# A change to a kernel

A Trainium2 kernel in Tile for eight cores. Each change is traced through the code before it is run; then its result is given, and at the end why.

## The inputs

From the reference program:

~~~python
kernel_name = 'mk_hybrid_d1_jaxref_r8_0c0990'
~~~

The reference program's inputs, by name, type and shape, before any split over the cores:

~~~text
L0_attn_a_x: bfloat16 [32, 256, 128]
L0_attn_a_Wq: bfloat16 [128, 128]
L0_attn_a_bq: bfloat16 [128]
L0_attn_a_Wk: bfloat16 [128, 16]
L0_attn_a_bk: bfloat16 [16]
L0_attn_a_Wv: bfloat16 [128, 16]
L0_attn_a_bv: bfloat16 [16]
L0_attn_a_Wo: bfloat16 [128, 128]
L0_attn_a_bo: bfloat16 [128]
L0_attn_b_Wqkv: bfloat16 [384, 128]
L0_attn_b_Wproj: bfloat16 [128, 128]
L0_attn_b_bproj: bfloat16 [128]
L0_ffn_W_exp: bfloat16 [128, 512]
L0_ffn_b_exp: bfloat16 [512]
L0_ffn_up_weights: bfloat16 [9, 256, 2, 2]
L0_ffn_up_bias: bfloat16 [512]
L0_ffn_down_weights: bfloat16 [9, 256, 2, 2]
L0_ffn_W_con: bfloat16 [512, 128]
L0_ffn_b_con: bfloat16 [128]
L0_ffn_down_bias: bfloat16 [128]
~~~

## The kernel

This version passes the check below.

~~~python
import numpy as np
import ml_dtypes
import concourse.bass as bass
from contextlib import ExitStack
from concourse import mybir
from concourse.libnrt import PhysicalAddress, get_dma_mask_from_physical, logical_to_physical_core_id
BF = mybir.dt.bfloat16
F32 = mybir.dt.float32
ACT = mybir.ActivationFunctionType
ALU = mybir.AluOpType
AX = mybir.AxisListType
NB = 4
T = 256
NTOK = NB * T
NEG = -1.0e30
SHIFT = 24.0
OK_LO, OK_HI = 1.0e-30, 1.0e30
LN_EPS = 1e-5
ATT_EPS = 1e-6
def input_shard_spec():
    return {"L0_attn_a_x": (("core_a", "core_b", "hbm"), None, None)}
def _consts():
    p = np.arange(128)
    cols = {}
    cols["I"] = np.eye(128)
    cols["C"] = np.eye(128) - 1.0 / 128
    cols["I4"] = (p[:, None] % 32 == p[None, :] % 32).astype(np.float64)
    ta = p % 32
    ua = np.arange(64)
    ok = (ua[None, :] >= ta[:, None]) & (ua[None, :] < ta[:, None] + 32)
    ma = np.where(ok, -SHIFT / 4, NEG)
    cols["MA"] = np.concatenate([ma, ma], axis=1)
    bm = (p[:, None] // 8 == p[None, :] // 8).astype(np.float64)
    cols["BM"] = np.concatenate([bm, bm], axis=1)
    perm = np.zeros((128, 128))
    for r in range(4):
        for j in range(4):
            for d in range(8):
                perm[(4 * r + j) * 8 + d, j * 32 + r * 8 + d] = 1.0
    cols["PERM"] = perm
    val = np.ones((128, 4))
    val[0:16, 0] = 0.0
    val[112:128, 3] = 0.0
    cols["VAL"] = val
    cols["OD"] = np.full((128, 1), 1.0 / 128)
    cols["AV"] = np.full((128, 128), 1.0 / 128)
    offs, arrs, o = {}, [], 0
    for k, a in cols.items():
        offs[k] = (o, a.shape[1])
        o += a.shape[1]
        arrs.append(a)
    return offs, np.concatenate(arrs, axis=1).astype(ml_dtypes.bfloat16)
def _rep():
    r = np.zeros((64, 7, 2, 128))
    for st in range(7):
        s = 1 << st
        for q in range(128):
            r[q % s, st, (q >> st) & 1, q] = 1.0
    return r.astype(ml_dtypes.bfloat16)
def mk(ap, dims, off=0):
    return bass.AP(ap.tensor, ap.offset + off, [list(ap.ap[0])] + [list(d) for d in dims])
def kernel(tc, ins, outs):
    nc = tc.nc
    g = lambda n: ins["L0_" + n][(slice(None),) * len(ins["L0_" + n].shape)]
    x_in = g("attn_a_x")
    out = outs[0][:, :, :]
    V, S, P, PE, SP = nc.vector, nc.scalar, nc.gpsimd, nc.tensor, nc.sync
    pid = nc.partition_id()
    offs, carr = _consts()
    ctab = nc.inline_tensor(carr, name="ctab")
    zer = nc.inline_tensor(np.zeros((1, 3584), ml_dtypes.bfloat16), name="zer")
    def run(gens):
        live = [[ge, d] for ge, d in gens]
        while live:
            for it in list(live):
                if it[1] > 0:
                    it[1] -= 1
                    continue
                try:
                    next(it[0])
                except StopIteration:
                    live.remove(it)
    def two(ge):
        for i, _ in enumerate(ge):
            if i % 2:
                yield
    with ExitStack() as es:
        cp = es.enter_context(tc.sbuf_pool(name="cp", bufs=1))
        wk = es.enter_context(tc.sbuf_pool(name="wk", bufs=4))
        psA = es.enter_context(tc.psum_pool(name="psA", bufs=4))
        psB = es.enter_context(tc.psum_pool(name="psB", bufs=4))
        def bank():
            return psB.tile([128, 512], F32, name="bank")
        def bankb():
            return psB.tile([128, 1024], BF, name="bank")
        def sbank():
            return psA.tile([128, 512], F32, name="sbank")
        mm = PE.matmul
        bs = ExitStack()
        bs.enter_context(tc.block(schedule_with_timeline_sim=True))
        xt = cp.tile([128, NB, 2, 128], BF, name="xt")
        xf = x_in.rearrange("b (p t) d -> p b t d", t=2)
        cst = cp.tile([128, carr.shape[1]], BF, name="cst")
        wq = cp.tile([128, 128], BF, name="wq")
        wkv = cp.tile([128, 32], BF, name="wkv")
        wo = cp.tile([128, 128], BF, name="wo")
        wqkv = cp.tile([128, 3, 128], BF, name="wqkv")
        wpr = cp.tile([128, 128], BF, name="wpr")
        wex = cp.tile([128, 512], BF, name="wex")
        wcn = cp.tile([128, 4, 128], BF, name="wcn")
        rowq = cp.tile([1, 4, 128], BF, name="rowq")
        rowk = cp.tile([1, 128], BF, name="rowk")
        rowo = cp.tile([1, 128], BF, name="rowo")
        rowp = cp.tile([1, 128], BF, name="rowp")
        row2 = cp.tile([2, 128], BF, name="row2")
        rowf = cp.tile([8, 128], BF, name="rowf")
        bvb = cp.tile([128, 16], BF, name="bvb")
        ones = cp.tile([2, 512], BF, name="ones")
        mhalf = cp.tile([128, 2], F32, name="mhalf")
        P.memset(mhalf[:], -0.5)
        S.preload_act_table_set("natural_log_exp_and_others")
        V.memset(rowq[:], 0.0)
        V.memset(rowk[:], 0.0)
        V.memset(ones[:], 1.0)
        one_row = ones[0:1, :]
        onesf = cp.tile([128, 512], BF, name="onesf")
        V.memset(onesf[:], 1.0)
        def warm(n):
            w = bank()
            for _ in range(n):
                mm(w[:], lhsT=onesf[:, 0:128], rhs=onesf[:], start=True, stop=True)
        warm(14)
        SP.dma_start(out=xt[:, 0], in_=xf[:, 0])
        S.dma_start(out=wq[:], in_=g("attn_a_Wq")[:, :])
        SP.dma_start(out=cst[:], in_=ctab[:])
        S.dma_start(out=wkv[:, 0:16], in_=g("attn_a_Wk")[:, :])
        SP.dma_start(out=xt[:, 1:4], in_=xf[:, 1:4])
        S.dma_start(out=wkv[:, 16:32], in_=g("attn_a_Wv")[:, :])
        bq = g("attn_a_bq")
        SP.dma_start(out=rowq[:].rearrange("o j (r s) -> o j r s", r=4)[:, :, :, 0:8],
                     in_=bq[:].rearrange("(r j d) -> j r d", r=4, j=4).unsqueeze(0))
        bk = g("attn_a_bk")
        for e in range(2):
            SP.dma_start(out=rowk[:].rearrange("o (g e s) -> o g e s", g=2, e=2)[:, :, e, 0:8],
                         in_=bk[:].rearrange("(g d) -> g d", g=2).unsqueeze(0))
        SP.dma_start(out=bvb[:], in_=g("attn_a_bv")[:].unsqueeze(0).to_broadcast([128, 16]))
        SP.dma_start(out=wo[:], in_=g("attn_a_Wo")[:, :])
        SP.dma_start(out=rowo[:], in_=g("attn_a_bo")[:].unsqueeze(0))
        def cn(name, rows=slice(0, 128)):
            o, n = offs[name]
            return cst[rows, o:o + n]
        I, C, I4, MA, BM, PERM, VAL, OD, AV = (cn(k) for k in
            ("I", "C", "I4", "MA", "BM", "PERM", "VAL", "OD", "AV"))
        rep = cp.tile([64, 7, 2, 128], BF, name="rep")
        SP.dma_start(out=rep[:], in_=nc.inline_tensor(_rep(), name="reptab")[:, :, :, :])
        tabs = {}
        for nm in ("up", "down"):
            w = g("ffn_%s_weights" % nm)
            for st in range(6, -1, -1):
                nb, s = 256 >> st, 1 << st
                t = cp.tile([s, nb, 4], BF, name="tab_%s%d" % (nm, st))
                SP.dma_start(out=t[:], in_=w[st].rearrange("(n s) i j -> s n (i j)", s=s))
                tabs[nm, st] = t
            v7 = cp.tile([128, 2, 4], BF, name="v7_" + nm)
            v8 = cp.tile([128, 2, 4], BF, name="v8_" + nm)
            SP.dma_start(out=v7[:], in_=w[7].rearrange("(n s) i j -> s n (i j)", s=128))
            SP.dma_start(out=v8[:], in_=w[8].rearrange("(n s) i j -> s n (i j)", s=128))
            tabs[nm, 7], tabs[nm, 8] = v7, v8
            if nm == "up":
                SP.dma_start(out=wex[:], in_=g("ffn_W_exp")[:, :])
        SP.dma_start(out=wcn[:], in_=g("ffn_W_con")[:, :].rearrange("(c p) d -> p c d", p=128))
        SP.dma_start(out=rowf[0:4, :], in_=g("ffn_b_exp")[:].rearrange("(c p) -> c p", p=128))
        SP.dma_start(out=rowf[4:8, :], in_=g("ffn_up_bias")[:].rearrange("(c p) -> c p", p=128))
        SP.dma_start(out=row2[0:1, :], in_=g("ffn_b_con")[:].unsqueeze(0))
        SP.dma_start(out=row2[1:2, :], in_=g("ffn_down_bias")[:].unsqueeze(0))
        SP.dma_start(out=rowp[:], in_=g("attn_b_bproj")[:].unsqueeze(0))
        SP.dma_start(out=wqkv[:], in_=g("attn_b_Wqkv")[:, :].rearrange("(k e) c -> e k c", e=128))
        SP.dma_start(out=wpr[:], in_=g("attn_b_Wproj")[:, :])
        xnt = cp.tile([128, NB, 2, 128], BF, name="xnt")
        mv = cp.tile([128, NB, 2, 2], F32, name="mv")
        rs1 = cp.tile([128, NB, 2], F32, name="rs1")
        def ln1(b):
            for t in range(2):
                st = wk.tile([128, 6], F32, name="bst")
                V.bn_stats(out=st[:], in_=xt[:, b, t, :])
                V.bn_aggr(out=mv[:, b, t, :], in_=st[:])
            V.tensor_scalar(out=rs1[:, b, :], in0=mv[:, b, :, 1], scalar1=LN_EPS, scalar2=None, op0=ALU.add)
            P.tensor_tensor(out=rs1[:, b, :], in0=rs1[:, b, :], in1=mhalf[:], op=ALU.pow)
        def ln1n(b):
            for t in range(2):
                V.tensor_scalar(out=xnt[:, b, t, :], in0=xt[:, b, t, :], scalar1=mv[:, b, t, 0:1],
                                scalar2=rs1[:, b, t:t + 1], op0=ALU.subtract, op1=ALU.mult)
        wqp = cp.tile([128, 4, 128], BF, name="wqp")
        wkp = cp.tile([128, 128], BF, name="wkp")
        Kp = [cp.tile([128, T + 32], BF, name="Kp%d" % b) for b in range(NB)]
        XN = [cp.tile([128, T + 32], BF, name="XN%d" % b) for b in range(NB)]
        V2 = [cp.tile([128, 4, 2, 18], BF, name="V2_%d" % b) for b in range(NB)]
        V.memset(wqp[:], 0.0)
        V.memset(wkp[:], 0.0)
        ln1(0)
        def presets(b):
            P.memset(mk(XN[b][:], [[T + 16, 2], [1, 16]]), 0.0)
            P.memset(mk(Kp[b][:], [[T + 16, 2], [1, 16]]), 0.0)
            P.memset(V2[b][:], 0.0)
            P.memset(mk(V2[b][0:64], [[18, 8]], 8), 1.0)
            P.memset(mk(V2[b][64:128], [[18, 8]], 17), 1.0)
        presets(0)
        V.tensor_copy(out=mk(wqp[:, 0, :], [[128, 4], [32, 4], [1, 8]]),
                      in_=mk(wq[:], [[8, 4], [32, 4], [1, 8]]))
        V.tensor_copy(out=mk(wkp[:], [[64, 2], [32, 2], [1, 8]]),
                      in_=mk(wkv[:], [[8, 2], [0, 2], [1, 8]]))
        ln1n(0)
        for b in range(1, NB):
            ln1(b)
            presets(b)
        bcolA = cp.tile([128, 8], F32, name="bcolA")
        bvm = cp.tile([128, 4, 16], BF, name="bvm")
        wop = cp.tile([128, 128], BF, name="wop")
        m1 = cp.tile([128, 1], F32, name="m1")
        P.memset(m1[:], -1.0)
        epsc = cp.tile([128, 1], F32, name="epsc")
        P.memset(epsc[:], ATT_EPS)
        epsl = cp.tile([128, 1], F32, name="epsl")
        P.memset(epsl[:], LN_EPS)
        mhalf4 = cp.tile([128, 4], F32, name="mhalf4")
        P.memset(mhalf4[:], -0.5)
        def setup_a():
            pb = bank()
            for k in range(4):
                mm(pb[:, k:k + 1], lhsT=rowq[:, k, :], rhs=one_row[:, 0:1], start=True, stop=True)
            mm(pb[:, 4:5], lhsT=rowk[:], rhs=one_row[:, 0:1], start=True, stop=True)
            mm(pb[:, 5:6], lhsT=rowo[:], rhs=one_row[:, 0:1], start=True, stop=True)
            V.tensor_copy(out=bcolA[:, 0:6], in_=pb[:, 0:6])
            V.tensor_tensor(out=bvm[:], in0=mk(bvb[:], [[0, 4], [1, 16]]), in1=mk(VAL, [[1, 4], [0, 16]]), op=ALU.mult)
        def setup_o():
            pb = bank()
            mm(pb[:, 0:128], lhsT=PERM, rhs=wo[:], start=True, stop=True)
            S.copy(out=wop[:], in_=pb[:, 0:128])
        def layernorm(xTb, xn_out, dve):
            p1 = bank()
            mm(p1[:, 0:T], lhsT=C, rhs=xTb, start=True, stop=True)
            sq = wk.tile([128, T], BF, name="sq")
            if dve:
                xc = wk.tile([128, T], BF, name="xc")
                V.tensor_copy(out=xc[:], in_=p1[:, 0:T])
                V.tensor_tensor(out=sq[:], in0=xc[:], in1=xc[:], op=ALU.mult)
            else:
                S.activation(out=sq[:], in_=p1[:, 0:T], func=ACT.Square)
            yield
            for t in range(2):
                mm(p1[:, T + t:T + t + 1], lhsT=sq[:, t * 128:(t + 1) * 128], rhs=OD, start=True, stop=True)
            vv = wk.tile([128, 2], F32, name="vv")
            V.tensor_scalar(out=vv[:], in0=p1[:, T:T + 2], scalar1=LN_EPS, scalar2=None, op0=ALU.add)
            rs = wk.tile([128, 2], BF, name="rs")
            P.tensor_tensor(out=rs[:], in0=vv[:], in1=mhalf[:], op=ALU.pow)
            yield
            yield
            p3 = bank()
            for t in range(2):
                mm(p3[:, t * 128:(t + 1) * 128], lhsT=mk(rs[:, t:t + 1], [[0, 128]]), rhs=I, start=True, stop=True)
            V.tensor_tensor(out=xn_out, in0=xTb, in1=p3[:, 0:T], op=ALU.mult)
            yield
        def keep_warm(n):
            if n:
                w = sbank()
                for _ in range(n):
                    mm(w[:, 0:T], lhsT=onesf[:, 0:128], rhs=onesf[:, 0:T], start=True, stop=True)
        def lnpair(xp, xn_out, on_act):
            p1 = bank()
            mm(p1[:], lhsT=C, rhs=xp, start=True, stop=True)
            if not on_act:
                keep_warm(6)
            sq = wk.tile([128, 512], BF, name="sq2")
            S.activation(out=sq[:], in_=p1[:], func=ACT.Square)
            yield
            p2 = bank()
            for t in range(4):
                mm(p2[:, t:t + 1], lhsT=sq[:, t * 128:(t + 1) * 128], rhs=OD, start=True, stop=True)
            rs = wk.tile([128, 4], BF, name="rs4")
            vv = wk.tile([128, 4], F32, name="vv4")
            if on_act:
                S.activation(out=vv[:], in_=p2[:, 0:4], func=ACT.Ln, bias=epsl[:])
                S.activation(out=rs[:], in_=vv[:], func=ACT.Exp, scale=-0.5)
            else:
                V.tensor_scalar(out=vv[:], in0=p2[:, 0:4], scalar1=LN_EPS, scalar2=None, op0=ALU.add)
                P.tensor_tensor(out=rs[:], in0=vv[:], in1=mhalf4[:], op=ALU.pow)
            yield
            if not on_act:
                keep_warm(6)
            p3 = bank()
            for h in range(2):
                for t in (2 * h, 2 * h + 1):
                    mm(p3[:, t * 128:(t + 1) * 128], lhsT=mk(rs[:, t:t + 1], [[0, 128]]), rhs=I, start=True, stop=True)
                V.tensor_tensor(out=xn_out[:, h * T:(h + 1) * T], in0=xp[:, h * T:(h + 1) * T], in1=p3[:, h * T:(h + 1) * T],
                                op=ALU.mult)
            yield
        def four(name):
            t = cp.tile([128, NB, T], BF, name=name)
            return t, [t[:, b, :] for b in range(NB)]
        (_, x1), (x2a, x2), (x3a, x3) = four("x1"), four("x2"), four("x3")
        (xn1, xn1b), (xn2, xn2b), (xn3, xn3b) = four("xn1"), four("xn2"), four("xn3")
        yo = cp.tile([128, NB, 2, 128], BF, name="yo")
        rall = cp.tile([128, NB, 32], F32, name="rall")
        mine = cp.tile([1, 1], F32, name="mine")
        fall = cp.tile([1, 8, 1], F32, name="fall")
        flag = cp.tile([1, 1], mybir.dt.int32, name="flag")
        def check():
            rf = rall[:].rearrange("p b n -> p (b n)")
            cl = cp.tile([128, NB * 32], F32, name="cl")
            V.tensor_scalar(out=cl[:], in0=rf, scalar1=OK_LO, scalar2=OK_HI, op0=ALU.max, op1=ALU.min)
            eq = cp.tile([128, NB * 32], BF, name="eq")
            V.tensor_tensor(out=eq[:], in0=cl[:], in1=rf, op=ALU.is_equal)
            pc = bank()
            mm(pc[0:1, 0:NB * 32], lhsT=onesf[:, 0:1], rhs=eq[:], start=True, stop=True)
            ct = cp.tile([1, 1], F32, name="ct")
            V.tensor_reduce(out=ct[:], in_=pc[0:1, 0:NB * 32], axis=AX.X, op=ALU.min)
            V.tensor_scalar(out=mine[:], in0=ct[:], scalar1=127.5, scalar2=None, op0=ALU.is_lt)
        def attn_a(b, slow=False):
            if b and not slow:
                ln1n(b)
            pb = bank()
            for t in range(2):
                mm(mk(pb[:], [[2, 128]], t), lhsT=xnt[:, b, t, :], rhs=I, start=True, stop=True)
            xn = XN[b][:, 16:16 + T]
            S.copy(out=xn, in_=pb[:, 0:T])
            if b == 0 and not slow:
                setup_a()
            yield
            Q = wk.tile([128, 1024], BF, name="Q")
            for h in range(2):
                pq = bank()
                for j in range(2):
                    mm(pq[:, j * T:(j + 1) * T], lhsT=wqp[:, 2 * h + j, :], rhs=xn, start=True, stop=True)
                if h == 0:
                    V.tensor_tensor(out=mk(Q[:], [[32, 2], [128, 8], [1, 32]], 64 * h),
                                    in0=mk(pq[:], [[T, 2], [32, 8], [1, 32]]),
                                    in1=mk(bcolA[:, 2 * h:2 * h + 1], [[1, 2], [0, 8], [0, 32]]), op=ALU.add)
                else:
                    for j in range(2):
                        S.activation(out=mk(Q[:], [[128, 8], [1, 32]], 64 * h + 32 * j),
                                     in_=mk(pq[:], [[32, 8], [1, 32]], j * T), func=ACT.Identity,
                                     bias=bcolA[:, 2 * h + j:2 * h + j + 1])
            pk = bank()
            mm(pk[:, 0:T], lhsT=wkp[:], rhs=xn, start=True, stop=True)
            S.activation(out=Kp[b][:, 16:16 + T], in_=pk[:, 0:T], func=ACT.Identity, bias=bcolA[:, 4:5])
            yield
            pv = bank()
            for n in range(8):
                m, e = n // 2, n % 2
                mm(pv[64 * e:64 * e + 64, m * 16:m * 16 + 16], lhsT=XN[b][:, 32 * n:32 * n + 64],
                   rhs=wkv[:, 16:32], start=True, stop=True)
            for e in range(2):
                r_ = slice(64 * e, 64 * e + 64)
                V.tensor_tensor(out=mk(V2[b][r_], [[36, 4], [18, 2], [1, 8]], 9 * e),
                                in0=pv[r_, 0:64].rearrange("p (m g d) -> p m g d", m=4, g=2),
                                in1=bvm[r_].rearrange("p m (g d) -> p m g d", g=2), op=ALU.add)
            if b == 0 and not slow:
                setup_o()
            mx = wk.tile([128, 4, 8], BF, name="mx") if slow else None
            rr = [slice(32 * r, 32 * r + 32) for r in range(4)]
            for h in range(2 if slow else 0):
                yield
                R2 = (2 * h, 2 * h + 1)
                pa = {r: sbank() for r in R2}
                for r in R2:
                    mm(pa[r][:], lhsT=I4, rhs=mk(MA, [[0, 8], [1, 64]]), start=True, stop=True)
                for n in range(8):
                    for r in R2:
                        mm(pa[r][:, n * 64:(n + 1) * 64], lhsT=Q[rr[r], 128 * n:128 * n + 128],
                           rhs=Kp[b][rr[r], 32 * n:32 * n + 64], start=False, stop=True, skip_group_check=True)
                for r in R2:
                    V.tensor_reduce(out=mx[:, r, :], in_=pa[r][:].rearrange("p (n u) -> p n u", n=8),
                                    axis=AX.X, op=ALU.max, negate=True)
            PT = wk.tile([128, 4, 512], BF, name="PT")
            for h in range(2):
                yield
                R2 = (2 * h, 2 * h + 1)
                ps = {r: sbank() for r in R2}
                for r in R2:
                    mm(ps[r][:], lhsT=MA, rhs=mk(I4, [[0, 4], [1, 128]]), start=True, stop=True)
                for n in range(8):
                    m, e = n // 2, n % 2
                    for r in R2:
                        mm(ps[r][64 * e:64 * e + 64, m * 128:(m + 1) * 128], lhsT=Kp[b][rr[r], 32 * n:32 * n + 64],
                           rhs=Q[rr[r], 128 * n:128 * n + 128], start=False, stop=True, skip_group_check=True)
                for r in R2:
                    for n in range(8 if slow else 0):
                        m, e = n // 2, n % 2
                        mm(ps[r][64 * e:64 * e + 64, m * 128:(m + 1) * 128], lhsT=mk(mx[:, r, n:n + 1], [[0, 64]]),
                           rhs=I, start=False, stop=True, skip_group_check=True)
                    ex = S.activation(out=PT[:, r, :], in_=ps[r][:], func=ACT.Exp)
            A["exp"].append(ex.ins)
            yield
            po = (sbank if b >= 3 else bank)()
            for r in range(4):
                for m in range(4):
                    mm(mk(po[:], [[36, 2], [1, 9]], m * 72 + r * 9), lhsT=PT[:, r, m * 128:(m + 1) * 128],
                       rhs=V2[b][:, m, r // 2, :], start=True, stop=True)
            ri = rall[:, b, :]
            V.reciprocal(out=ri, in_=mk(po[:], [[9, 32]], 8))
            on = wk.tile([128, 32, 8], BF, name="on")
            V.tensor_tensor(out=on[:], in0=mk(po[:], [[9, 32], [1, 8]]), in1=mk(ri, [[1, 32], [0, 8]]), op=ALU.mult)
            oT = wk.tile([128, T], BF, name="oT")
            V.transpose(out=oT[:], in_=on[:].rearrange("p n d -> p (n d)"))
            yield
            py = (sbank if b >= 3 else bank)()
            mm(py[:, 0:T], lhsT=wop[:], rhs=oT[:], start=True, stop=True)
            for t in range(2):
                mm(mk(py[:], [[2, 128]], t), lhsT=xt[:, b, t, :], rhs=I, start=False, stop=True, skip_group_check=True)
            late = b == 3
            if late:
                V.tensor_scalar(out=x1[b], in0=py[:, 0:T], scalar1=bcolA[:, 5:6], scalar2=None, op0=ALU.add)
            else:
                S.activation(out=x1[b], in_=py[:, 0:T], func=ACT.Identity, bias=bcolA[:, 5:6])
            yield
            yield from layernorm(x1[b], xn1b[b], late)
        W = {}
        A = {k: [] for k in ("exp", "gelu", "tab", "rd", "gelu2")}
        def prep():
            Gm, Vc = {}, {}
            for nm in ("up", "down"):
                vc = cp.tile([128, 2, 2, 2, 2], BF, name="Vc_" + nm)
                for c1o in range(2):
                    P.tensor_tensor(out=vc[:, c1o], in0=mk(tabs[nm, 8][:], [[4, 2], [1, 2], [0, 2]], 2 * c1o),
                                    in1=mk(tabs[nm, 7][:], [[2, 2], [4, 2], [1, 2]]), op=ALU.mult)
                Vc[nm] = vc
            for nm in ("up", "down"):
                f0, f1 = bank(), bank()
                o = 0
                F = {}
                for st in range(6, -1, -1):
                    nb, s = 256 >> st, 1 << st
                    dst = f0[:] if st == 0 else f1[:, o:o + 2 * nb]
                    for i in range(2):
                        mm(dst, lhsT=rep[0:s, st, i, :], rhs=tabs[nm, st][:, :, 2 * i:2 * i + 2],
                           start=(i == 0), stop=(i == 1))
                    F[st] = dst
                    if st:
                        o += 2 * nb
                gp = wk.tile([128, 8], BF, name="gst6")
                V.tensor_copy(out=gp[:], in_=F[6])
                for st in range(5, -1, -1):
                    n = 256 >> st
                    gn = cp.tile([128, 512], BF, name="G_" + nm) if st == 0 else wk.tile([128, 2 * n], BF, name="gst%d" % st)
                    V.tensor_tensor(out=gn[:].rearrange("p (n j) -> p n j", j=2), in0=F[st].rearrange("p (n j) -> p n j", j=2),
                                    in1=mk(gp[:], [[1, n], [0, 2]]), op=ALU.mult)
                    gp = gn
                Gm[nm] = gp
                yield
            for b in range(NB):
                P.memset(vext[b][:, :, 128:256], 1.0)
            Du = cp.tile([128, 4, 4, 128], BF, name="Du")
            Wd = cp.tile([128, 4, 4, 128], BF, name="Wd")
            for c in range(4):
                P.tensor_tensor(out=Du[:, c], in0=mk(I, [[0, 4], [1, 128]]),
                                in1=mk(Vc["up"][:], [[4, 4], [0, 128]], c), op=ALU.mult)
                yield
            for c in range(4):
                P.tensor_tensor(out=Wd[:, c], in0=mk(wcn[:, c, :], [[0, 4], [1, 128]]),
                                in1=mk(Vc["down"][:], [[1, 4], [0, 128]], 4 * c), op=ALU.mult)
                yield
            bcolB = cp.tile([128, 8], F32, name="bcolB")
            pb = bankb()
            PE.transpose(pb[:, 0:8], rowf[:], I[0:8, 0:8])
            V.tensor_copy(out=bcolB[:], in_=pb[:, 0:8])
            bex = cp.tile([128, 4], BF, name="bex")
            V.tensor_copy(out=bex[:], in_=pb[:, 0:4])
            wexT = cp.tile([128, 4, 128], BF, name="wexT")
            pb = bank()
            for c in range(4):
                mm(pb[:, c * 128:(c + 1) * 128], lhsT=wex[:, c * 128:(c + 1) * 128], rhs=C, start=True, stop=True)
            S.copy(out=wexT[:].rearrange("p c d -> p (c d)"), in_=pb[:, 0:512])
            yield
            muT = cp.tile([128, 4, 128], BF, name="muT")
            pb = bankb()
            for c in range(4):
                PE.transpose(pb[:, c * 128:(c + 1) * 128], Gm["up"][:, c * 128:(c + 1) * 128], I)
            S.copy(out=muT[:].rearrange("p c d -> p (c d)"), in_=pb[:, 0:512])
            yield
            R = cp.tile([128, 4, 128], BF, name="R")
            pb, pb2 = bank(), bank()
            for c in range(4):
                mm(pb[:, c * 128:(c + 1) * 128], lhsT=muT[:, c, :], rhs=wexT[:, c, :], start=True, stop=True)
                mm(pb2[:, c:c + 1], lhsT=muT[:, c, :], rhs=bex[:, c:c + 1], start=True, stop=True)
            S.copy(out=R[:].rearrange("p c d -> p (c d)"), in_=pb[:])
            rb = cp.tile([128, 4], F32, name="rb")
            V.tensor_copy(out=rb[:], in_=pb2[:, 0:4])
            yield
            b1 = cp.tile([128, 4], F32, name="b1")
            b1t = cp.tile([128, 4, 4], F32, name="b1t")
            V.tensor_tensor(out=b1t[:], in0=Vc["up"][:].rearrange("p a b c d -> p (a b) (c d)"),
                            in1=mk(rb[:], [[0, 4], [1, 4]]), op=ALU.mult)
            V.tensor_reduce(out=b1[:], in_=b1t[:], axis=AX.X, op=ALU.add)
            V.tensor_tensor(out=b1[:], in0=b1[:], in1=bcolB[:, 4:8], op=ALU.add)
            W1 = cp.tile([128, 512], BF, name="W1")
            pb = bank()
            for c in range(4):
                mm(pb[:], lhsT=R[:, c, :], rhs=Du[:, c].rearrange("p a b -> p (a b)"), start=(c == 0), stop=(c == 3))
            S.copy(out=W1[:], in_=pb[:])
            yield
            colB = cp.tile([128, 2], F32, name="colB")
            ybb = cp.tile([128, 128], F32, name="ybb")
            pb = bank()
            mm(pb[:, 0:1], lhsT=row2[:], rhs=ones[:, 0:1], start=True, stop=True)
            mm(pb[:, 1:2], lhsT=rowp[:], rhs=one_row[:, 0:1], start=True, stop=True)
            mm(pb[:, 128:256], lhsT=ones[:, 0:128], rhs=row2[:], start=True, stop=True)
            V.tensor_copy(out=colB[:], in_=pb[:, 0:2])
            V.tensor_copy(out=ybb[:], in_=pb[:, 128:256])
            yield
            W2 = cp.tile([128, 4, 128], BF, name="W2")
            pb = bank()
            for c in range(4):
                for co in range(4):
                    mm(pb[:, c * 128:(c + 1) * 128], lhsT=Gm["down"][:, c * 128:(c + 1) * 128], rhs=Wd[:, co, c, :],
                       start=(co == 0), stop=(co == 3))
            S.copy(out=W2[:].rearrange("p c d -> p (c d)"), in_=pb[:])
            yield
            wqkvU = cp.tile([128, 3, 128], BF, name="wqkvU")
            wqkvT = cp.tile([128, 3, 128], BF, name="wqkvT")
            wprT = cp.tile([128, 128], BF, name="wprT")
            pb = bankb()
            for k in range(3):
                PE.transpose(pb[:, k * 128:(k + 1) * 128], wqkv[:, k, :], I)
            PE.transpose(pb[:, 384:512], wpr[:], I)
            S.copy(out=wqkvU[:].rearrange("p c d -> p (c d)"), in_=pb[:, 0:384])
            S.copy(out=wprT[:], in_=pb[:, 384:512])
            yield
            pb = bank()
            mm(pb[:, 0:384], lhsT=C, rhs=wqkvU[:].rearrange("p c d -> p (c d)"), start=True, stop=True)
            S.copy(out=wqkvT[:].rearrange("p c d -> p (c d)"), in_=pb[:, 0:384])
            V.tensor_copy(out=every[:, :, 0, 0:1], in_=wqkvT[:, 0:1, 0:NB].rearrange("p a b -> p b a"))
            for h in range(2):
                SP.dma_start(out=every[:, 2 * h:2 * h + 2].rearrange("p b r f -> p (b r f)"),
                             in_=zer[0:1, :].to_broadcast([128, 3584]))
            W.update(W1=W1, W2=W2, b1=b1, wqkvT=wqkvT, wprT=wprT, ycol=colB[:, 0:1], pcol=colB[:, 1:2], ybb=ybb)
        vext = [cp.tile([128, 2, 256], BF, name="vext%d" % b) for b in range(NB)]
        every = cp.tile([128, NB, 7, 256], BF, name="every")
        def after(key):
            st = ExitStack()
            here = nc.cur_bb.bb.instructions
            for i in A[key]:
                if any(i is k for k in here):
                    st.enter_context(tc.issue_after(i))
            return st
        def ffn_h(xn, key, mine):
            n = xn.shape[-1]
            G = wk.tile([128, 4, 2 * T], BF, name="Gf")
            for c in range(4):
                ph = sbank()
                mm(ph[:, 0:n], lhsT=W["W1"][:, c * 128:(c + 1) * 128], rhs=xn, start=True, stop=True)
                with after(key):
                    ge = S.activation(out=G[:, c, 0:n], in_=ph[:, 0:n], func=ACT.Gelu, bias=W["b1"][:, c:c + 1])
            A[mine].append(ge.ins)
            return G
        def pair(t, q):
            return t[:, 2 * q:2 * q + 2, :].rearrange("p b t -> p (b t)")
        def ffn1(q):
            G = ffn_h(pair(xn1, q), "exp", "gelu")
            yield
            for j in range(2):
                b = 2 * q + j
                py = bank()
                o = py[:, 0:T]
                for c in range(4):
                    mm(o, lhsT=W["W2"][:, c, :], rhs=G[:, c, j * T:(j + 1) * T], start=(c == 0), stop=(c == 3))
                V.scalar_tensor_tensor(out=x2[b], in0=o, scalar=W["ycol"], in1=x1[b], op0=ALU.add, op1=ALU.add)
            yield
            yield from lnpair(pair(x2a, q), pair(xn2, q), True)
        def attn_b(b):
            xn = xn2b[b]
            pq, pv = bank(), bank()
            mm(pq[:], lhsT=AV, rhs=onesf[:], start=True, stop=True)
            mm(pq[:, 0:T], lhsT=W["wqkvT"][:, 0, :], rhs=xn, start=False, stop=True, skip_group_check=True)
            for t in range(2):
                mm(pq[:, T + t * 128:T + (t + 1) * 128], lhsT=xn[:, t * 128:(t + 1) * 128], rhs=W["wqkvT"][:, 1, :],
                   start=False, stop=True, skip_group_check=True)
                mm(pv[:, t * 128:(t + 1) * 128], lhsT=xn[:, t * 128:(t + 1) * 128], rhs=W["wqkvT"][:, 2, :],
                   start=True, stop=True)
            ee = wk.tile([128, 512], BF, name="ee")
            with after("tab"):
                S.activation(out=ee[:], in_=pq[:], func=ACT.Exp, bias=m1[:])
            ph = wk.tile([128, 512], BF, name="phi")
            V.scalar_tensor_tensor(out=ph[:], in0=ee[:], scalar=1.0, in1=pq[:], op0=ALU.min, op1=ALU.max)
            S.copy(out=vext[b][:, :, 0:128], in_=pv[:, 0:T].rearrange("p (t e) -> p t e", t=2))
            yield
            pkv = bank()
            for t in range(2):
                mm(pkv[:, 0:256], lhsT=ph[:, T + t * 128:T + (t + 1) * 128], rhs=vext[b][:, t, :],
                   start=(t == 0), stop=(t == 1))
            kv = wk.tile([128, 256], BF, name="kv")
            V.tensor_tensor(out=kv[:], in0=pkv[:, 0:256], in1=BM, op=ALU.mult)
            yield
            pn = sbank()
            mm(pn[:, T:2 * T], lhsT=kv[:, 128:256], rhs=ph[:, 0:T], start=True, stop=True)
            mm(pn[:, 0:T], lhsT=kv[:, 0:128], rhs=ph[:, 0:T], start=True, stop=True)
            ld = wk.tile([128, T], F32, name="ld")
            S.activation(out=ld[:], in_=pn[:, T:2 * T], func=ACT.Ln, bias=epsc[:])
            rd = wk.tile([128, T], F32, name="rd")
            A["rd"].append(S.activation(out=rd[:], in_=ld[:], func=ACT.Exp, scale=-1.0).ins)
            ob = wk.tile([128, T], BF, name="ob")
            V.tensor_tensor(out=ob[:], in0=pn[:, 0:T], in1=rd[:], op=ALU.mult)
            yield
            py = bank()
            mm(py[:, 0:T], lhsT=W["wprT"][:], rhs=ob[:], start=True, stop=True)
            V.scalar_tensor_tensor(out=x3[b], in0=py[:, 0:T], scalar=W["pcol"], in1=x2[b], op0=ALU.add, op1=ALU.add)
            yield
        def attn_bp(q):
            for _ in zip(attn_b(2 * q), attn_b(2 * q + 1)):
                yield
            yield from lnpair(pair(x3a, q), pair(xn3, q), False)
        def ffn2(bs):
            G = ffn_h(xn3[:, bs[0]:bs[-1] + 1, :].rearrange("p b t -> p (b t)"), "rd", "gelu2")
            yield
            for j, b in enumerate(bs):
                py = bank()
                for t in range(2):
                    mm(py[:, t * 128:(t + 1) * 128], lhsT=mk(x3[b], [[2, 128]], t), rhs=I, start=(t == 0),
                       stop=True, skip_group_check=(t > 0))
                for c in range(4):
                    for t in range(2):
                        mm(py[:, t * 128:(t + 1) * 128], lhsT=mk(G[:, c, :], [[2, 128]], j * T + t),
                           rhs=W["W2"][:, c, :], start=False, stop=True, skip_group_check=True)
                V.tensor_tensor(out=yo[:, b], in0=py[:, 0:T].rearrange("p (t d) -> p t d", t=2),
                                in1=mk(W["ybb"][:], [[0, 2], [1, 128]]), op=ALU.add)
        group = [list(range(8))]
        of = out.rearrange("(r b) (p t) d -> p b r (t d)", r=8, t=2)
        def finish(flags):
            with tc.collective(replica_groups=group, shared_outs=[every[:], fall[:]], sems=NB + flags) as cc:
                if flags:
                    inc = cc.remote_dma_broadcast_einops(fall[:], mine[:], remote_sem=cc.sems[NB], repeat="R p f -> S p R f")
                    cc.wait_inc(cc.sems[NB], inc, acquire=[fall[:]])
                for arm in tc.SwitchCoreId([mybir.EngineType.Pool], n=128):
                    rank = arm.logical % 8
                    base = arm.logical - rank
                    phys = [logical_to_physical_core_id(base + r, arm.node_id_4) for r in range(8)]
                    masks = [get_dma_mask_from_physical(phys[r], phys[0]) for r in range(8)]
                    pa = PhysicalAddress.from_phys(phys[0], node_id=arm.node_id_4)
                    if not rank:
                        cc.wait_entry_barrier(synchronizes=[every[:]])
                    for b in range(NB):
                        if rank:
                            cc.remote_dma(every[:, b, rank - 1, :], yo[:, b].rearrange("p t d -> p (t d)"),
                                          remote_sem=cc.sems[b], pid=pa.pnc, routing_id=pa.rid, dma_engine_mask=masks[rank])
                        else:
                            cc.wait_inc(cc.sems[b], sum(bin(m).count("1") for m in masks[1:]), acquire=[every[:, b]])
            with tc.If(pid == 0):
                for b in range(NB):
                    SP.dma_start(out=of[:, b, 0], in_=yo[:, b].rearrange("p t d -> p (t d)"))
                for b in range(NB):
                    (SP if b % 2 else S).dma_start(out=of[:, b, 1:8], in_=every[:, b])
        run([(attn_a(0), 0), (attn_a(1), 1), (two(prep()), 3), (attn_a(2), 4), (attn_a(3), 6)])
        check()
        run([(ffn1(q), 0) for q in range(2)])
        with after("gelu"):
            A["tab"].append(S.preload_act_table_set("natural_log_exp_and_others").ins)
        run([(attn_bp(q), 0) for q in range(2)])
        run([(ffn2(u), k * 0) for k, u in enumerate(((0,), (1,), (2, 3)))])
        bs.close()
        finish(1)
        V.tensor_reduce(out=flag[:], in_=fall[:].rearrange("p r f -> p (r f)"), axis=AX.X, op=ALU.max)
        bad = nc.values_load(flag[0:1, 0:1], min_val=0, max_val=1)
        with tc.If(bad != 0):
            run([(attn_a(b, True), 0) for b in range(NB)])
            run([(ffn1(q), 0) for q in range(2)])
            S.preload_act_table_set("natural_log_exp_and_others")
            run([(attn_bp(q), 0) for q in range(2)])
            run([(ffn2(u), k * 0) for k, u in enumerate(((0,), (1,), (2, 3)))])
            finish(0)
~~~

## The check

Each version is built for the chip and then run in the instruction-level simulator with its race detector on. The run must end, and the outputs must be finite and agree with the reference within bounds. A version can fail by a data race, a semaphore race, a deadlock, NaN or inf, wrong values, a read of memory that it has not written, or a refusal by the build. The simulator fills memory that was never written with NaN and refuses most reads of bytes that still belong to an earlier tile. Tile gives a tile its slot at its first write; tiles of one tag take their slots in the order in which the code first writes them, while other ready work may be reordered; a deadlock over slots is found when the kernel is built.

## Change 1, to the kernel above

~~~diff
--- before.py
+++ after.py
@@ -13,7 +13,7 @@
 T = 256
 NTOK = NB * T
 NEG = -1.0e30
-SHIFT = 24.0
+SHIFT = 192.0
 OK_LO, OK_HI = 1.0e-30, 1.0e30
 LN_EPS = 1e-5
 ATT_EPS = 1e-6
~~~

### Trace

1. The diff has one hunk: `SHIFT = 24.0` becomes `SHIFT = 192.0`. `_consts` uses it in `ma = np.where(ok, -SHIFT / 4, NEG)`, so the columns `MA` of `cst` change value. No shape, pool tag, bank, semaphore or index changes.

2. Constant value. An allowed entry goes from -6 to -48. -48 is exact in bfloat16 (1.5 × 32), so the table loses nothing. `NEG` is untouched at -1e30, and four of them make -4e30, finite in fp32. The table width stays 128, so `offs` and the `cst` DMA are unchanged.

3. Where the constant lands on the fast path. `mm(ps[r][:], lhsT=MA, rhs=mk(I4, [[0, 4], [1, 128]]), start=True, ...)` gives out[u, q] = the sum over p of MA[p, u]·I4[p, q]. I4 has a one where p%32 == q%32, so four rows contribute: 4 × -48 = -192. The score matmuls follow with `start=False`; the bits set by the first matmul make them add, as the Trainium skill states on PSUM. Every allowed score is therefore s - 192, where it was s - 24.

4. Does exp stay in range? `S.activation(out=PT[:, r, :], in_=ps[r][:], func=ACT.Exp)` writes bfloat16. exp(-192) is about 4e-84, far below the smallest fp32 subnormal of about 1.4e-45. A nonzero result needs s above about 89. For the range test to accept it, 1/sum ≤ 1e30, the sum must reach 1e-30, which needs s of about 120 or more, as the window holds only 32 keys.

5. Can s be that large? The input distribution is not printed. If the old shift stayed on its fast path, 1/sum ≥ 1e-30 bounds each row's s - 24 by about 69, so s ≤ 93. Typical scores lie well below that. After the change, s - 192 ≤ -99 on such rows, which leaves zero or a lost subnormal. Block 0, head 0: PT columns become 0. The middle block and block 3 use the same table and behave alike.

6. The denominators. `V2` carries ones at columns 8 and 17, so `po` column 8 of each group of nine is the sum of PT = 0. `V.reciprocal(out=ri, in_=mk(po[:], [[9, 32]], 8))` then makes 1/0 = inf in `rall[:, b, :]`. The next line, `V.tensor_tensor(out=on[:], in0=mk(po...), in1=mk(ri, ...), op=ALU.mult)`, forms 0 × inf = NaN. No clamp stands between the two instructions.

7. Does a line close this? `check()` clamps `rall` into [1e-30, 1e30] as `cl`; inf becomes 1e30, `is_equal` gives 0, the column count falls below 127.5 and `mine` is 1. That instruction runs after all four `attn_a` generators and only raises a flag. It does not stop `on`, `oT`, `x1`, `layernorm`, `ffn1`, `attn_bp` or `ffn2` from carrying NaN. `finish(1)` even ships `yo` with NaN to core 0 and to `out`.

8. The repair branch. `finish(1)` broadcasts `mine` to `fall`; the maximum is 1, so `bad != 0` on all cores and they enter the `tc.If` together. With `slow`, `pa` holds s - 192 per query (I4 against MA gives the same -192), and `mx` = -(max s - 192). Adding it to `ps` leaves s - max, up to bfloat16 rounding of `mx`: near 192 the spacing is 1, so the error is at most 0.5, common to one row and cancelled by the division. The sum is then about 0.6 or more, so reciprocals are finite.

9. Is anything stale in the second run? `on`, `x1` to `x3`, `xn1` to `xn3`, `yo` and `every` are rewritten; `vext` ones, `wop`, `W` and `xnt` did not come from the NaN data. Core 0 writes `of` again in `finish(0)`. Final values would therefore be finite and close to the reference.

10. Ranking. No order, slot or space concern arises from a constant. What remains is the inf at `V.reciprocal` and the NaN at `on` on the first pass, which come on every schedule unless scores exceed about 90. The check lists finite outputs and the unwritten-memory NaN fill; whether it also stops at a NaN in the middle is not shown in the code. If intermediate values are watched, the run ends there, long before the branch repairs them; if only final outputs count, the slow branch rescues it. The forecast leans towards a non-finite value met on the way, with a pass through the slow branch as the main alternative.

Verdict before the run: it produces NaN or inf (chance of passing: 38 in 100).

### Result

The version produced NaN or inf.

~~~text
concourse.bass_interp.WorkerFailure: Worker process crashed during simulation: 1 (exit code 1), 2 (exit code 1), 3 (exit code 1), 4 (exit code 1), 5 (exit code 1), 6 (exit code 1), 7 (exit code 1), 8 (exit code 1)
Worker 1 raised bass_rust.NonfiniteError: rall_306 has 32768 nonfinite elements, 100%
(The other workers' errors are in this exception's `raised`, and on stderr.)
~~~

## Why change 1 failed

Another version passed the same check. Against the failing version:

~~~diff
--- before.py
+++ after.py
@@ -13,8 +13,8 @@
 T = 256
 NTOK = NB * T
 NEG = -1.0e30
-SHIFT = 192.0
-OK_LO, OK_HI = 1.0e-30, 1.0e30
+SHIFT = 40.0
+OK_LO, OK_HI = 1.0e-35, 1.0e30
 LN_EPS = 1e-5
 ATT_EPS = 1e-6
 def input_shard_spec():
~~~

The rule comes from the message: the simulator stops in mid-kernel when an instruction such as this `tensor_tensor` reads a nonfinite tile, here `rall_306`.

`-SHIFT / 4` becomes -48. `mm(ps[r][:], lhsT=MA, ...)` adds four such rows, so every allowed score starts at -192. `S.activation(out=PT[:, r, :], ..., func=ACT.Exp)` writes bfloat16, where exp(-192), about 4e-84, is zero. The ones columns of `V2` then sum zeros, and `V.reciprocal(out=ri, ...)` gives inf for every denominator of a block. The message says 100%. Its count, 32768, is 128 × 32 × 8, the size of the operand `in1=mk(ri, [[1, 32], [0, 8]])`, which reads each of one block's reciprocals eight times to form `on`. The reciprocal's own write has 4096 elements and the read in `check()` 16384, so the count fits the read for `on`, and the 100% covers that one block.

The repair's `SHIFT = 40.0` removes the inf: exp(-40) is about 4e-18, an ordinary value. This cures the cause. `OK_LO = 1.0e-35` only lets sums up to 1e35 stay on the fast path; it cannot remove an inf.

In the failing code the inf would be caught: `cl` becomes 1e30, `eq` 0, `mine` 1, and the branch under `tc.If(bad != 0)` recomputes with each row's own maximum and rewrites `of` (not run).

On a chip the slow branch would overwrite the bad rows, so only the checker objects.

The trace in hindsight. The forecast was right. Step 6 decided it: zero denominators become inf in `rall`, the tile the message names.

Step 4's "A nonzero result needs s above about 89" takes the fp32 limit of 1.4e-45. `PT` is bfloat16, whose smallest subnormal is about 9e-41, so s must be near 100. Step 5's cap of 93 still lies below that. Step 10's "unless scores exceed about 90" repeats the same slip.

Step 7's "runs after all four `attn_a` generators" is too strong as a matter of data: of what they compute, `check()` reads only `rall`, though the first write of its `bank` tile still comes after those of their `bank` tiles.

Step 5 guessed that the old kernel stayed on its fast path, the inputs not being printed; the 100% settles only that the scores of the block that was read were too small for 192. The result also settles step 10's doubt: an intermediate inf ends the run when an instruction such as this `tensor_tensor` reads it.

To carry over. When a fixed softmax shift changes, compute exp of the shifted scores in the output dtype, and check that the denominator cannot be zero before its reciprocal. A later fallback branch does not help where the checker stops at the first read of a nonfinite tile.
